# A change to a kernel

A Trainium2 kernel in Tile for eight cores. Each change is traced through the code before it is run; then its result is given, and at the end why.

## The inputs

From the reference program:

~~~python
kernel_name = 'mk_prb_d1_jaxref_r4_aa847f'
_drawn_inputs = setup_float32
def setup_float32(seed: int=0):
    np.random.seed(seed)
    _w = jnp.asarray
    def _L0_attn_setup():
        import jax, jax.numpy as jnp
        import numpy as np
        import math
        THETA = 500.0
        SCALE = 1.0
        NUM_HEADS = 16
        def apply_rope(t, theta=THETA, scale=SCALE):
            D = t.shape[-1]
            L = t.shape[-2]
            half = D // 2
            freqs = 1.0 / theta ** (jnp.arange(half, dtype=jnp.float32) / half)
            angles = scale * jnp.arange(L, dtype=jnp.float32)[:, None] * freqs[None, :]
            cos = jnp.cos(angles)
            sin = jnp.sin(angles)
            t1, t2 = (t[..., :half], t[..., half:])
            return jnp.concatenate([t1 * cos - t2 * sin, t1 * sin + t2 * cos], axis=-1)
        key = jax.random.key(0)
        k1, k2, k3 = jax.random.split(key, 3)
        B, L, Dm = (2, 1024, 256)
        x = jax.random.normal(k1, (B, L, Dm), dtype=jnp.float32)
        w_qkv = jax.random.normal(k2, (Dm, 3 * Dm), dtype=jnp.float32) * (1.0 / math.sqrt(Dm))
        b_qkv = jnp.zeros((3 * Dm,), dtype=jnp.float32)
        w_out = jax.random.normal(k3, (Dm, Dm), dtype=jnp.float32) * (1.0 / math.sqrt(Dm))
        b_out = jnp.zeros((Dm,), dtype=jnp.float32)
        return {'x': x, 'w_qkv': w_qkv, 'b_qkv': b_qkv, 'w_out': w_out, 'b_out': b_out}
    _L0_attn_in = _L0_attn_setup()
    def _L0_ffn_setup():
        import jax, jax.numpy as jnp
        import numpy as np
        B, S, D, T = (4, 1024, 256, 8)
        key = jax.random.key(0)
        k1, k2, k3, k4 = jax.random.split(key, 4)
        x = jax.random.normal(k1, (B, S, D), dtype=jnp.float32)
        tile_sigs = jax.random.normal(k2, (T, D), dtype=jnp.float32)
        bound = 1.0 / np.sqrt(D)
        W = jax.random.uniform(k3, (T, D, D), minval=-bound, maxval=bound, dtype=jnp.float32)
        b = jax.random.uniform(k4, (T, D), minval=-bound, maxval=bound, dtype=jnp.float32)
        return {'x': x, 'tile_sigs': tile_sigs, 'W': W, 'b': b}
    _L0_ffn_in = _L0_ffn_setup()
    _d = {'L0_attn_x': _L0_attn_in['x'], 'L0_attn_w_qkv': _L0_attn_in['w_qkv'], 'L0_attn_b_qkv': _L0_attn_in['b_qkv'], 'L0_attn_w_out': _L0_attn_in['w_out'], 'L0_attn_b_out': _L0_attn_in['b_out'], 'L0_ffn_tile_sigs': _L0_ffn_in['tile_sigs'], 'L0_ffn_W': _L0_ffn_in['W'], 'L0_ffn_b': _L0_ffn_in['b']}
    _x0 = _d['L0_attn_x']
    _d['L0_attn_x'] = jax.random.normal(jax.random.fold_in(jax.random.key(0), 1), (2, 2048, 256), dtype=_x0.dtype)
    del _x0
    return _d
def setup_float32(seed=0):
    import zlib
    import numpy as np
    out = dict(_drawn_inputs(seed))
    spreads = {'L0_attn_b_qkv': (0.0, 0.1), 'L0_attn_b_out': (0.0, 0.1)}
    factors = {}
    for name, (base, spread) in spreads.items():
        noise = np.random.default_rng([zlib.crc32(name.encode()), seed]).standard_normal(out[name].shape)
        drawn = base * np.exp(spread * noise) if base else spread * noise
        out[name] = jnp.asarray(drawn.astype(out[name].dtype))
    for name, factor in factors.items():
        out[name] = (out[name] * factor).astype(out[name].dtype)
    return out
def setup_inputs():
    return {k: jnp.asarray(v).astype(jnp.bfloat16) for k, v in setup_float32(0).items()}
~~~

## The kernel

This version passes the check below.

~~~python
import numpy as np
import ml_dtypes
from contextlib import ExitStack
import concourse.bass as bass
import concourse.tile as tile
from concourse import mybir
from concourse.replica_groups import get_cc_xor_peer_info
dt = mybir.dt
A = mybir.AluOpType
AF = mybir.ActivationFunctionType
BF = dt.bfloat16
F32 = dt.float32
PSUM = bass.MemoryType.PSUM
ET = mybir.EngineType
L = 2048
D = 256
H = 16
NCH = 4
QB = 256
SAFE = 57600.0
BLK = ((0, 256), (256, 128), (384, 128))
NB = len(BLK)
def input_shard_spec():
    return {"L0_attn_x": ("core_a", None, None)}
def _rope_table():
    half = 8
    freqs = (1.0 / np.float32(500.0) ** (np.arange(half, dtype=np.float32) / np.float32(half))).astype(np.float32)
    ang = (np.arange(L, dtype=np.float32)[:, None] * freqs[None, :]).astype(np.float32)
    cos, sin = np.cos(ang), np.sin(ang)
    i = np.arange(128) % 8
    blk = (np.arange(128) % 32) // 8
    tab = np.empty((NCH, 128, 512), np.float32)
    for g in range(NCH):
        tok = np.concatenate([g * 512 + 4 * np.arange(128) + j for j in range(4)])
        c, s = cos[tok].T[i], sin[tok].T[i]
        b = blk[:, None]
        tab[g] = np.where(b < 2, c, np.where(b == 2, s, -s))
    return tab.astype(ml_dtypes.bfloat16)
def _rope_sum():
    m = np.zeros((128, 128), np.float32)
    for s in range(4):
        for i in range(8):
            for ob, ibs in ((0, (0, 3)), (1, (1, 2)), (2, (1, 2)), (3, (0, 3))):
                for ib in ibs:
                    m[32 * s + 8 * ib + i, 32 * s + 8 * ob + i] = 1.0
    return m.astype(ml_dtypes.bfloat16)
def kernel(tc, ins, outs):
    nc = tc.nc
    x = ins["L0_attn_x"][0]
    wqkv = ins["L0_attn_w_qkv"]
    bqkv = ins["L0_attn_b_qkv"]
    wout = ins["L0_attn_w_out"]
    bout = ins["L0_attn_b_out"]
    sigs = ins["L0_ffn_tile_sigs"]
    W = ins["L0_ffn_W"]
    fb = ins["L0_ffn_b"]
    out = outs[0]
    tk_d = nc.inline_tensor(_rope_table(), name="ropetab")
    cm = np.zeros((128, 416), np.float32)
    cm[:, 0:128] = np.eye(128)
    cm = cm.astype(ml_dtypes.bfloat16)
    even = (np.arange(128) // 32) % 2 == 0
    cm[:, 128:256] = _rope_sum() * even
    cm[:, 256:384] = _rope_sum() * ~even
    cm[:, 384:416] = (np.arange(128)[:, None] // 32) == (np.arange(32)[None, :] % 4)
    cm_d = nc.inline_tensor(cm, name="cmats")
    im = np.zeros((128, 16), np.float32)
    im[:, 0:8] = np.arange(8)
    im[:, 8] = np.arange(128) % 32 >= 16
    im[:, 10] = 1e-5
    for h in range(4):
        im[:, 12 + h] = np.arange(128) // 32 == h
    iota_d = nc.inline_tensor(im, name="iota8")
    with ExitStack() as es:
        cp = es.enter_context(tc.tile_pool(name="const", bufs=1))
        wk = es.enter_context(tc.tile_pool(name="work", bufs=2))
        pp = es.enter_context(tc.tile_pool(name="pbuf", bufs=7))
        ps = es.enter_context(tc.tile_pool(name="ps", bufs=2, space=PSUM))
        pa = es.enter_context(tc.tile_pool(name="pa", bufs=2, space=PSUM))
        pacc = es.enter_context(tc.tile_pool(name="pacc", bufs=1, space=PSUM))
        def aux(shape=(128, 512), dtype=F32):
            return pa.tile(list(shape), dtype, name="aux", tag="aux")
        es.enter_context(tc.manual_schedule(engines={ET.PE, ET.DVE, ET.Pool, ET.Activation}))
        pid = nc.sync.partition_id()
        xs = [cp.tile([128, 4, D], BF, name=f"xs{g}") for g in range(NCH)]
        tk = [cp.tile([128, 512], BF, name=f"tk{g}") for g in range(NCH)]
        chunk = [(pid + g) % 4 for g in range(NCH)]
        def load_x(g):
            nc.sync.dma_start(out=xs[g][:], in_=x[bass.ds(chunk[g] * 512, 512), :].rearrange("(p j) d -> p j d", j=4))
        def load_tk(g):
            nc.sync.dma_start(out=tk[g][:], in_=tk_d[bass.ds(chunk[g], 1), :, :][0])
        cmt = cp.tile([128, 416], BF, name="cmt")
        ident = cmt[:, 0:128]
        rsum = [cmt[:, 128:256], cmt[:, 256:384]]
        bones = cmt[:, 384:416]
        wq_s = cp.tile([128, 2, 768], BF, name="wq_s")
        bq1 = cp.tile([1, 768], BF, name="bq1")
        im_s = cp.tile([128, 16], F32, name="im_s")
        iota = im_s[:, 0:8]
        load_x(0)
        nc.scalar.dma_start(out=wq_s[:, :, 0:512], in_=wqkv[:, 0:512].rearrange("(c p) n -> p c n", p=128))
        nc.scalar.dma_start(out=bq1[:], in_=bqkv[:].unsqueeze(0))
        nc.scalar.dma_start(out=im_s[:], in_=iota_d[:, :])
        nc.scalar.dma_start(out=cmt[:], in_=cm_d[:, :])
        load_tk(0)
        nc.sync.dma_start(out=wq_s[:, :, 512:768], in_=wqkv[:, 512:768].rearrange("(c p) n -> p c n", p=128))
        warm = cp.tile([128, 512], BF, name="warm")
        nc.vector.memset(warm[:], 1.0)
        ones = cp.tile([128, 128], BF, name="ones_s")
        nc.vector.memset(ones[:], 1.0)
        mhalf = cp.tile([128, 4], F32, name="mhalf")
        nc.gpsimd.memset(mhalf[:], -0.5)
        for g in range(1, NCH):
            load_x(g)
            load_tk(g)
        sg_s = cp.tile([8, D], BF, name="sg_s")
        nc.sync.dma_start(out=sg_s[:], in_=sigs[:, :])
        wo = cp.tile([128, 2, D], BF, name="wo")
        nc.sync.dma_start(out=wo[:], in_=wout[:, :].rearrange("(c p) n -> p c n", p=128))
        w2 = cp.tile([128, 2, 8, D], BF, name="w2")
        for c in range(2):
            nc.sync.dma_start(out=w2[:, c], in_=W[:, c * 128:(c + 1) * 128, :].rearrange("t p e -> p t e"))
        fb9 = cp.tile([128, D], BF, name="fb9")
        ohx = cp.tile([128, 4, 128], BF, name="ohx")
        ohT = cp.tile([128, 4, 128], BF, name="ohT")
        bo1 = cp.tile([1, D], BF, name="bo1")
        vt = [cp.tile([128, 4, H, 32], BF, name=f"vt{g}") for g in range(NCH)]
        kT = [cp.tile([128, 4, 512], BF, name=f"kT{g}") for g in range(NCH)]
        qza = cp.tile([128, 4, 2, 512], BF, name="qza")
        xnT = [cp.tile([128, 2, 512], BF, name=f"xnT{g}") for g in range(NCH)]
        mv0 = cp.tile([128, 4, 2], F32, name="mv0")
        bcol = cp.tile([128, 8], F32, name="bcol")
        wE = cp.tile([128, 2, 2, H, 2, 16], BF, name="wE")
        bE = cp.tile([1, 2, H, 2, 16], BF, name="bE")
        def dup_view(t, off):
            return t[:, off:off + 256].rearrange("p (h i) -> p h i", h=H).unsqueeze(2).to_broadcast([t.shape[0], H, 2, 16])
        for w in range(2):
            nc.gpsimd.tensor_copy(bE[:, w], dup_view(bq1, 256 * w))
        wEf = wE[:].rearrange("p c w h a i -> p c w (h a i)")
        bEf = bE[:].rearrange("p w h a i -> p w (h a i)")
        xnb = [cp.tile([128, 4, D], BF, name=f"xnb{g}") for g in range(NCH)]
        def ln_stats(g, js, mv):
            st = wk.tile([128, 4, 6], F32, name="st")
            for j in js:
                nc.vector.bn_stats(st[:, j], xs[g][:, j])
            for j in js:
                nc.vector.bn_aggr(mv[:, j], st[:, j])
        def ln_pool(g, js, mv):
            a, b = js[0], js[-1] + 1
            n = b - a
            ve = wk.tile([128, 4], F32, name="ve")
            nc.gpsimd.tensor_scalar(ve[:, 0:n], mv[:, a:b, 1], 1.0, 1e-5, A.mult, A.add)
            rstd = wk.tile([128, 4], F32, name="rstd")
            nc.gpsimd.tensor_tensor(rstd[:, 0:n], ve[:, 0:n], mhalf[:, 0:n], A.pow)
            nm = wk.tile([128, 4], F32, name="nm")
            nc.gpsimd.tensor_tensor(nm[:, 0:n], mv[:, a:b, 0], rstd[:, 0:n], A.mult)
            nc.gpsimd.tensor_scalar(nm[:, 0:n], nm[:, 0:n], -1.0, 0.0, A.mult, A.add)
            for i, j in enumerate(js):
                nc.gpsimd.tensor_scalar(xnb[g][:, j], xs[g][:, j], rstd[:, i:i + 1], nm[:, i:i + 1], A.mult, A.add)
        mvg = {g: cp.tile([128, 4, 2], F32, name=f"mvg{g}") for g in range(1, NCH)}
        def ln_steps(g):
            out = [lambda j=j: ln_stats(g, (j,), mvg[g]) for j in range(4)]
            out.append(lambda: (ln_pool(g, range(4), mvg[g]), vones(g)))
            return out
        def transp(dst, src, js):
            n = len(js)
            tp = aux((128, 2, n, 128), BF)
            for c in range(2):
                for i, j in enumerate(js):
                    nc.tensor.transpose(tp[:, c, i], src[:, j, c * 128:(c + 1) * 128], ident)
            nc.vector.tensor_copy(dst[:, :, js[0] * 128:(js[-1] + 1) * 128], tp[:].rearrange("p c j t -> p c (j t)"))
        def proj_k(g, c, t0=0, t1=512):
            kp = aux((128, t1 - t0))
            for dc in range(2):
                nc.tensor.matmul(kp[:], wEf[:, dc, 1, 128 * c:128 * (c + 1)], xnT[g][:, dc, t0:t1], start=dc == 0, stop=dc == 1)
            nc.vector.scalar_tensor_tensor(kT[g][:, c, t0:t1], kp[:], bcol[:, 4 + c:5 + c], tk[g][:, t0:t1], A.add, A.mult)
        qub = {}
        def proj_q(c, b):
            t0, t1 = b * QB, (b + 1) * QB
            qp = aux((128, QB))
            for dc in range(2):
                nc.tensor.matmul(qp[:], wEf[:, dc, 0, 128 * c:128 * (c + 1)], xnT[0][:, dc, t0:t1], start=dc == 0, stop=dc == 1)
            qub[c, b] = cp.tile([128, QB], BF, name=f"qu{c}_{b}")
            nc.vector.scalar_tensor_tensor(qub[c, b][:], qp[:], bcol[:, c:c + 1], tk[0][:, t0:t1], A.add, A.mult)
        def rope_q(c, b, fast=False):
            t0, t1 = b * QB, (b + 1) * QB
            q2 = aux((128, 2, QB))
            for u in range(2):
                nc.tensor.matmul(q2[:, u], rsum[u], qub[c, b][:], start=True, stop=True)
            if fast:
                nc.vector.tensor_copy(qza[:, c, 0, t0:t1], q2[:, 0])
                nc.scalar.copy(qza[:, c, 1, t0:t1], q2[:, 1])
            else:
                nc.vector.tensor_copy(qza[:, c, :, t0:t1], q2[:])
        def proj_v(g, jp):
            vp = aux((128, 2, 256))
            for jj in range(2):
                j = 2 * jp + jj
                for dc in range(2):
                    nc.tensor.matmul(vp[:, jj], xnT[g][:, dc, j * 128:(j + 1) * 128], wq_s[:, dc, 512:768], start=dc == 0, stop=dc == 1)
            (nc.scalar.copy if g == 0 else nc.vector.tensor_copy)(vt[g][:, 2 * jp:2 * jp + 2, :, 0:16], vp[:].rearrange("p j (h i) -> p j h i", h=H))
        def vones(g):
            nc.gpsimd.memset(vt[g][:, :, :, 16:32], 1.0)
        def bias_cols():
            bp = aux((128, 8))
            for w in range(2):
                for c in range(4):
                    nc.tensor.matmul(bp[:, 4 * w + c:4 * w + c + 1], bEf[:, w, 128 * c:128 * (c + 1)], ones[0:1, 0:1], start=True, stop=True)
            nc.vector.tensor_copy(bcol[:], bp[:])
        base = cp.tile([128, 4, D], F32, name="base")
        oh = cp.tile([128, 4, 8], F32, name="oh")
        sT = cp.tile([128, 2, 8], BF, name="sT")
        xT = cp.tile([128, 2, 512], BF, name="xT")
        nmean = cp.tile([128, 4], F32, name="nmean")
        ssum = cp.tile([128, 8], F32, name="ssum")
        sgn = cp.tile([8, D], BF, name="sgn")
        sgl = cp.tile([8, D], BF, name="sgl")
        def ffn_init():
            nc.gpsimd.memset(fb9[:], 0.0)
            nc.gpsimd.memset(ohx[:], 0.0)
            nc.gpsimd.memset(ohx[:, :, 0:1], 1.0)
            nc.sync.dma_start(out=fb9[1:9, :], in_=fb[:, :])
            nc.sync.dma_start(out=bo1[:], in_=bout[:].unsqueeze(0))
            nc.vector.tensor_scalar(sgn[:], sg_s[:], 0.0, None, A.is_gt)
            nc.vector.tensor_scalar(sgl[:], sg_s[:], 0.0, None, A.is_lt)
            nc.vector.tensor_tensor(sgn[:], sgn[:], sgl[:], A.subtract)
        def ffn_sign():
            sp = aux((128, 2, 8), BF)
            for c in range(2):
                nc.tensor.transpose(sp[:, c], sgn[:, c * 128:(c + 1) * 128], ident[0:8, 0:8])
            nc.vector.tensor_copy(sT[:], sp[:])
        scr = cp.tile([128, 4, 8], F32, name="scr")
        m8 = cp.tile([128, 4, 8], F32, name="m8")
        i8 = cp.tile([128, 4, 8], dt.uint32, name="i8")
        fi = cp.tile([128, 4], F32, name="fi")
        def route_a():
            rp = aux((128, 5, 8))
            for c in range(2):
                nc.tensor.matmul(rp[:, 4], ones[:], sT[:, c], start=c == 0, stop=c == 1)
            for j in range(4):
                for c in range(2):
                    nc.tensor.matmul(rp[:, j], xT[:, c, j * 128:(j + 1) * 128], sT[:, c], start=c == 0, stop=c == 1)
            nc.vector.tensor_copy(ssum[:], rp[:, 4])
            nc.vector.tensor_scalar(nmean[:], mv0[:, :, 0], -1.0, None, A.mult)
            for j in range(4):
                nc.vector.scalar_tensor_tensor(scr[:, j], ssum[:], nmean[:, j:j + 1], rp[:, j], A.mult, A.add)
        def route_b():
            for j in range(4):
                nc.vector.max_with_indices(m8[:, j], i8[:, j], scr[:, j])
        def route_c():
            nc.vector.tensor_copy(fi[:], i8[:, :, 0])
            for j in range(4):
                nc.vector.tensor_scalar(oh[:, j], iota, fi[:, j:j + 1], None, A.is_equal)
            nc.vector.tensor_copy(ohx[:, :, 1:9], oh[:])
        def ffn_oht():
            op = aux((128, 4, 128), BF)
            for j in range(4):
                nc.tensor.transpose(op[:, j], ohx[:, j], ident)
            nc.vector.tensor_copy(ohT[:], op[:])
        def ffn_part(j, q):
            yp = aux((128, 2, 256))
            for dc in range(2):
                nc.tensor.matmul(yp[:], xnT[0][:, dc, j * 128:(j + 1) * 128], w2[:, dc, 2 * q:2 * q + 2], start=dc == 0, stop=dc == 1)
            for u in range(2):
                t = 2 * q + u
                prev = xs[0][:, j] if t == 0 else base[:, j]
                nc.vector.scalar_tensor_tensor(base[:, j], yp[:, u], oh[:, j, t:t + 1], prev, A.mult, A.add)
        bvc = cp.tile([128, 2], BF, name="bvc")
        def out_bias_a():
            bvp = aux((128, 2))
            for c in range(2):
                nc.tensor.matmul(bvp[:, c:c + 1], bq1[:, 512 + 128 * c:640 + 128 * c], ones[0:1, 0:1], start=True, stop=True)
            nc.vector.tensor_copy(bvc[:], bvp[:])
        def out_bias_b():
            bop = aux((1, 256))
            for c in range(2):
                nc.tensor.matmul(bop[:], bvc[:, c:c + 1], wo[:, c], start=c == 0, stop=c == 1)
            nc.vector.tensor_tensor(fb9[0:1, :], bop[:], bo1[:], A.add)
        def tiles_of(qn, jp):
            return (2 * jp, 2 * jp + 1) if qn == 256 else (0, 1, 2, 3)
        def attn_unit(b, g, c, jp, sp):
            q0, qn = BLK[b]
            sc = ps.tile([128, 1024], F32, name="slot", tag="slot")
            for t, j in enumerate(tiles_of(qn, jp)):
                for r in range(2):
                    nc.tensor.matmul(
                        sc[:, r * 512 + t * qn:r * 512 + (t + 1) * qn],
                        kT[g][64 * r:64 * r + 64, c, j * 128:(j + 1) * 128],
                        qza[64 * r:64 * r + 64, c, sp, q0:q0 + qn],
                        start=True, stop=True, tile_position=(64 * r, 0))
            p = pp.tile([128, 1024], BF, name="pexp")
            nc.scalar.activation(p[:], sc[:], AF.Exp, scale=0.25)
            return p
        def attn_pv(acc, p2, b, g, c, jp):
            qn = BLK[b][1]
            for t, j in enumerate(tiles_of(qn, jp)):
                for s in range(4):
                    u = s // 2
                    nc.tensor.matmul(
                        acc[32 * s:32 * s + 32, c * qn:(c + 1) * qn],
                        vt[g][:, j, 4 * c + s],
                        p2[s % 2][:, u * 512 + t * qn:u * 512 + (t + 1) * qn],
                        start=(g == 0 and j == 0 and c * qn % 512 == 0),
                        stop=(g == NCH - 1 and j == 3),
                        tile_position=(0, 32 * s), skip_group_check=True)
        oN = {}
        aSb = {}
        def grab(acc, b, c):
            qn = BLK[b][1]
            aSb[b, c] = cp.tile([128, qn], BF, name=f"aS{b}_{c}")
            nc.vector.tensor_copy(aSb[b, c][:], acc[:, c * qn:(c + 1) * qn])
        def norm_c(b, *cs):
            nh = BLK[b][1] // 128
            n = len(cs)
            tp = aux((128, n, nh, 128), BF)
            for i, c in enumerate(cs):
                for h in range(nh):
                    nc.tensor.transpose(tp[:, i, h], aSb[b, c][:, h * 128:(h + 1) * 128], ident)
            rl = wk.tile([128, n, nh, 4], F32, name="rl")
            if cs[0] == 0:
                oN[b] = cp.tile([128, nh, 4, 4, 16], BF, name=f"oN{b}")
            tv = tp[:].rearrange("p n h (s e) -> p (n h s) e", s=4)
            rv_ = rl[:].rearrange("p n h s -> p (n h s)")
            nc.vector.reciprocal(rv_, tv[:, :, 16])
            for i, c in enumerate(cs):
                nc.vector.tensor_tensor(oN[b][:, :, c], tp[:, i].rearrange("p h (s e) -> p h s e", s=4)[:, :, :, 0:16],
                                        rl[:, i].unsqueeze(3).to_broadcast([128, nh, 4, 16]), A.mult)
        oT = {}
        def back_t(b, *ccs):
            nh = BLK[b][1] // 128
            n = len(ccs)
            tp = aux((128, n, nh, 128), BF)
            for i, cc in enumerate(ccs):
                for h in range(nh):
                    nc.tensor.transpose(tp[:, i, h], oN[b][:, h, 2 * cc:2 * cc + 2].rearrange("p c s i -> p (c s i)"), ident)
            if ccs[0] == 0:
                oT[b] = cp.tile([128, 2, nh, 128], BF, name=f"oT{b}")
            nc.vector.tensor_copy(oT[b][:, ccs[0]:ccs[-1] + 1], tp[:])
        res = [cp.tile([128, qn // 128, D], BF, name=f"res{b}") for b, (q0, qn) in enumerate(BLK)]
        recv = [cp.tile([128, 8, qn // 128 * D], BF, name=f"recv{b}") for b, (q0, qn) in enumerate(BLK)]
        ov = out.rearrange("b l d -> (b l) d").rearrange("(r p j) d -> p r j d", r=8, j=4)
        opt = {}
        def out_pre(b, last=False):
            t0, nh = BLK[b][0] // 128, BLK[b][1] // 128
            if last:
                o2 = ps.tile([128, 1024], F32, name="slot", tag="slot")
                opt[b] = [o2[:, 0:256]]
            else:
                o2 = aux((128, nh, 256))
                opt[b] = [o2[:, t] for t in range(nh)]
            for t in range(nh):
                nc.tensor.matmul(opt[b][t], ohT[:, t0 + t], fb9[:], start=True, stop=False)
                for cc in range(2):
                    nc.tensor.matmul(opt[b][t], fbT[b][:, cc, t], wo[:, cc], start=False, stop=False)
                nc.tensor.matmul(opt[b][t], oT[b][:, 0, t], wo[:, 0], start=False, stop=False)
                if not last:
                    nc.tensor.matmul(opt[b][t], oT[b][:, 1, t], wo[:, 1], start=False, stop=True)
        def out_fin(b, last=False):
            t0, nh = BLK[b][0] // 128, BLK[b][1] // 128
            if last:
                nc.tensor.matmul(opt[b][0], oT[b][:, 1, 0], wo[:, 1], start=False, stop=True)
            for t in range(nh):
                nc.vector.tensor_tensor(res[b][:, t], opt[b][t], base[:, t0 + t], A.add)
        fbT = [cp.tile([128, 2, qn // 128, 128], BF, name=f"fbT{b}") for b, (q0, qn) in enumerate(BLK)]
        sq = [cp.tile([128, 4, 512], BF, name=f"sq{g}") for g in range(NCH + 1)]
        nrm = cp.tile([128, NCH + 1], F32, name="nrm")
        kmx = cp.tile([128, 1], F32, name="kmx")
        okc = cp.tile([128, 1], BF, name="okc")
        cnt = cp.tile([1, 1], dt.int32, name="cnt")
        def square_k(g):
            for c in range(4):
                nc.gpsimd.tensor_tensor(sq[g][:, c], kT[g][:, c], kT[g][:, c], A.mult)
        def square_q(b):
            for c in range(4):
                nc.gpsimd.tensor_tensor(sq[NCH][:, c, b * QB:(b + 1) * QB], qub[c, b][:], qub[c, b][:], A.mult)
        def bound(i):
            bp = aux()
            for c in range(4):
                nc.tensor.matmul(bp[32 * c:32 * c + 32, :], bones, sq[i][:, c], start=True, stop=True,
                                 tile_position=(0, 32 * c), skip_group_check=True)
            nc.vector.reduce_max(nrm[:, i:i + 1], bp[:], axis=mybir.AxisListType.X)
        def bound_ok():
            nc.vector.reduce_max(kmx[:], nrm[:, 0:NCH], axis=mybir.AxisListType.X)
            nc.vector.tensor_scalar(okc[:], nrm[:, NCH:NCH + 1], kmx[:], SAFE, A.mult, A.is_le)
        def bound_count():
            fp = aux((1, 1))
            nc.tensor.matmul(fp[:], okc[:], ones[:, 0:1], start=True, stop=True)
            nc.vector.tensor_copy(cnt[:], fp[:])
        def true_max_path(live_p, live_acc):
            fbN = cp.tile([128, 4, 16, 16], BF, name="fbN")
            ks = cp.tile([128, 4, 512], BF, name="ks")
            vs = cp.tile([128, 16, 32], BF, name="vs")
            qs = cp.tile([128, 128], BF, name="qs")
            pT = cp.tile([128, 16, 128], BF, name="pT")
            m2 = cp.tile([128, 4], F32, name="m2")
            with tc.For_i(0, 4) as c:
                with tc.For_i(0, 4) as hs:
                    with tc.For_i(0, 4) as i:
                        for g in range(NCH):
                            nc.scalar.copy(ks[:, g], kT[g][:, bass.ds(c, 1), :][:, 0])
                            nc.vector.tensor_copy(vs[:, 4 * g:4 * g + 4], vt[g][:, :, bass.ds(c * 4 + hs, 1), :][:, :, 0])
                        nc.vector.tensor_tensor(qs[:], qza[:, bass.ds(c, 1), 0, bass.ds(i * 128, 128)][:, 0],
                                                qza[:, bass.ds(c, 1), 1, bass.ds(i * 128, 128)][:, 0], A.add)
                        nc.vector.tensor_scalar(qs[:], qs[:], im_s[:, bass.ds(hs + 12, 1)], None, A.mult)
                        sl = [ps.tile([128, 1024], F32, name="slot", tag="slot") for _ in range(2)]
                        for g in range(NCH):
                            nc.tensor.matmul(sl[g // 2][:, (g % 2) * 512:(g % 2 + 1) * 512], qs[:], ks[:, g], start=True, stop=True)
                        for k in range(2):
                            nc.vector.reduce_max(m2[:, k:k + 1], sl[k][:], axis=mybir.AxisListType.X)
                        nc.vector.reduce_max(m2[:, 2:3], m2[:, 0:2], axis=mybir.AxisListType.X)
                        nc.vector.tensor_scalar(m2[:, 3:4], m2[:, 2:3], -0.25, None, A.mult)
                        for k in range(2):
                            pe = wk.tile([128, 8, 128], BF, name="pe")
                            nc.scalar.activation(pe[:].rearrange("p k t -> p (k t)"), sl[k][:], AF.Exp, bias=m2[:, 3:4], scale=0.25)
                            tp = aux((128, 8, 128), BF)
                            for t in range(8):
                                nc.tensor.transpose(tp[:, t], pe[:, t], ident)
                            nc.vector.tensor_copy(pT[:, 8 * k:8 * k + 8], tp[:])
                        ov_ = aux((128, 32))
                        for t in range(16):
                            nc.tensor.matmul(ov_[:], pT[:, t], vs[:, t], start=t == 0, stop=t == 15)
                        rl = wk.tile([128, 1], F32, name="rlf")
                        nc.vector.reciprocal(rl[:], ov_[:, 16:17])
                        nc.vector.tensor_scalar(fbN[:, bass.ds(i, 1), bass.ds(c * 4 + hs, 1), :][:, 0, 0], ov_[:, 0:16], rl[:], None, A.mult)
            for b, (q0, qn) in enumerate(BLK):
                nh = qn // 128
                tp = aux((128, 2, nh, 128), BF)
                for cc in range(2):
                    for h in range(nh):
                        nc.tensor.transpose(tp[:, cc, h], fbN[:, q0 // 128 + h, 8 * cc:8 * cc + 8].rearrange("p a i -> p (a i)"), ident)
                nc.vector.tensor_copy(fbT[b][:], tp[:])
            nc.vector.memset(qza[:], 0.0)
            for c in range(4):
                nc.vector.tensor_scalar(aSb[0, c][:], warm[:, 0:256], im_s[:, 8:9], None, A.mult)
            for g in range(NCH):
                nc.vector.memset(vt[g][:, :, :, 0:16], 0.0)
            for p in live_p:
                nc.vector.memset(p[:], 1.0)
            nc.vector.tensor_scalar(live_acc, warm[:], im_s[:, 8:9], None, A.mult)
        def send(b):
            t0, nh = BLK[b][0] // 128, BLK[b][1] // 128
            with tc.collective(replica_groups=[list(range(8))], shared_outs=[recv[b][:]], sems=1, stream=f"s{b}") as cc:
                for arm in tc.SwitchCoreId([ET.Pool, ET.SP]):
                    rank = arm.logical % 8
                    node = arm.node_id_4
                    if rank:
                        peer = get_cc_xor_peer_info(arm.logical, rank, node_id_4=node)
                        cc.remote_dma(recv[b][:, rank], res[b][:].rearrange("p t d -> p (t d)"), remote_sem=cc.sems[0],
                                      pid=peer.peer_pid, routing_id=peer.peer_routing_id, dma_engine_mask=peer.peer_dma_mask)
                    else:
                        cc.wait_entry_barrier(synchronizes=[])
                        nc.sync.dma_start(out=ov[:, 0, t0:t0 + nh, :], in_=res[b][:])
                        tot = 0
                        for r in range(1, 8):
                            tot += bin(get_cc_xor_peer_info(arm.logical + r, r, node_id_4=node).peer_dma_mask).count("1")
                        cc.wait_inc(cc.sems[0], tot, acquire=[recv[b][:]])
                        nc.sync.dma_start(out=ov[:, 1:8, t0:t0 + nh, :],
                                          in_=recv[b][:, 1:8].rearrange("p r (t d) -> p r t d", t=nh))
        def warm_up(n):
            wp = aux()
            for _ in range(n):
                nc.tensor.matmul(wp[:], warm[:, 0:128], warm[:], start=True, stop=True)
        sd2 = wk.tile([128, 4], F32, name="sd2")
        nc.scalar.activation(sd2[:, 0:1], warm[:, 0:1], AF.Sqrt)
        warm_up(13)
        for dc in range(2):
            nc.vector.tensor_copy(wE[:, dc, 0], dup_view(wq_s[:, dc], 0))
            nc.scalar.copy(wE[:, dc, 1], dup_view(wq_s[:, dc], 256))
        ln_stats(0, (0, 1), mv0)
        sd = wk.tile([128, 4], F32, name="sd")
        rs0 = wk.tile([128, 4], F32, name="rs0")
        nc.scalar.activation(sd[:, 0:2], mv0[:, 0:2, 1], AF.Sqrt, bias=im_s[:, 10:11])
        ln_stats(0, (2,), mv0)
        def norm0(js):
            nc.vector.reciprocal(rs0[:, js[0]:js[-1] + 1], sd[:, js[0]:js[-1] + 1])
            for j in js:
                nc.vector.tensor_scalar(xnb[0][:, j], xs[0][:, j], mv0[:, j, 0:1], rs0[:, j:j + 1], A.subtract, A.mult)
        norm0((0, 1))
        ln_stats(0, (3,), mv0)
        nc.scalar.activation(sd[:, 2:4], mv0[:, 2:4, 1], AF.Sqrt, bias=im_s[:, 10:11])
        nc.scalar.activation(sd2[:, 2:3], warm[:, 0:1], AF.Exp)
        bias_cols()
        warm_up(2)
        transp(xnT[0], xnb[0], (0, 1))
        ln_stats(1, (0,), mvg[1])
        warm_up(2)
        proj_q(0, 0)
        proj_k(0, 0, 0, 256)
        rope_q(0, 0, True)
        warm_up(1)
        norm0((2, 3))
        vones(0)
        steps = []
        steps.append(lambda: transp(xnT[0], xnb[0], (2, 3)))
        steps.append(lambda: proj_k(0, 0, 256, 512))
        steps.append(lambda: proj_q(1, 0))
        steps.append(lambda: proj_k(0, 1, 0, 256))
        steps.append(lambda: rope_q(1, 0))
        steps.append(lambda: proj_v(0, 0))
        steps.append(lambda: proj_k(0, 1, 256, 512))
        steps.append(lambda: proj_q(2, 0))
        steps.append(lambda: (proj_v(0, 1), rope_q(2, 0)))
        steps.append(lambda: proj_k(0, 2))
        steps.append(lambda: proj_q(3, 0))
        steps.append(lambda: (rope_q(3, 0), proj_k(0, 3)))
        doubles = [(b, g, c, jp) for b in range(NB) for g in range(NCH) for c in range(4) for jp in range(BLK[b][1] // 128)]
        pend = []
        acc = {}
        def acc_of(b):
            if b == 0:
                if 0 not in acc:
                    acc[0] = pacc.tile([128, 1024], F32, name="acc")
                return acc[0]
            if 1 not in acc:
                acc[1] = pacc.tile([128, 1024], F32, name="acc")
            return acc[1][:, 512 * (b - 1):512 * b]
        def retire(item):
            p2, dd = item
            b, g, c, jp = dd
            attn_pv(acc_of(b), p2, *dd)
            if g == NCH - 1 and tiles_of(BLK[b][1], jp)[-1] == 3:
                return lambda: grab(acc_of(b), b, c)
            return None
        units = [(n, sp) for n in range(len(doubles)) for sp in range(2)]
        sched = {}
        def at(u, *fs):
            sched.setdefault(u, []).extend(fs)
        for i in range(16):
            for _ in range((1, 3, 2, 2)[i] if i < 4 else 1):
                if steps:
                    at(i, steps.pop(0))
        at(0, ln_steps(1)[1])
        at(1, ln_steps(1)[2])
        at(3, *ln_steps(1)[3:])
        for g, us in ((2, (12, 14, 16, 18, 18)), (3, (26, 28, 30, 32, 32))):
            for u, f in zip(us, ln_steps(g)):
                at(u, f)
        for g, us in ((1, (11, 13, 15, 21, 25, 17, 19)), (2, (23, 27, 33, 37, 41, 31, 35)), (3, (39, 43, 47, 51, 53, 45, 49))):
            at(us[0], lambda g=g: transp(xnT[g], xnb[g], range(4)))
            for c in range(4):
                at(us[1 + c], lambda g=g, c=c: proj_k(g, c))
            for jp in range(2):
                at(us[5 + jp], lambda g=g, jp=jp: proj_v(g, jp))
        at(20, ffn_init)
        at(29, lambda: transp(xT, xs[0], range(4)))
        at(32, ffn_sign)
        at(34, route_a)
        at(38, route_b)
        at(40, route_c)
        at(42, ffn_oht)
        at(55, lambda: proj_q(0, 1))
        for cn in range(4):
            at(57 + 2 * cn, lambda c=cn: rope_q(c, 1), (lambda c=cn: proj_q(c + 1, 1)) if cn < 3 else out_bias_a)
        at(64, out_bias_b)
        at(68, bound_count)
        def ffn_at(j, us):
            for q, u in enumerate(us):
                at(u, lambda q=q: ffn_part(j, q))
        ffn_at(0, (65, 67, 69, 71))
        ffn_at(1, (73, 81, 83, 85))
        ffn_at(2, (91, 93, 95, 99))
        ffn_at(3, (107, 109, 111, 113))
        at(75, lambda: norm_c(0, 0, 1))
        at(77, lambda: norm_c(0, 2, 3))
        at(79, lambda: back_t(0, 0, 1))
        at(87, lambda: out_pre(0))
        at(89, lambda: (out_fin(0), send(0)))
        at(97, lambda: norm_c(1, 0, 1))
        at(101, lambda: norm_c(1, 2, 3))
        at(103, lambda: back_t(1, 0, 1))
        at(105, lambda: (out_pre(1), out_fin(1), send(1)))
        at(125, lambda: norm_c(2, 0))
        at(127, lambda: norm_c(2, 1))
        at(19, lambda: square_k(0))
        at(33, lambda: square_k(1))
        at(42, lambda: square_k(2))
        at(43, lambda: square_q(0))
        at(54, lambda: square_k(3))
        at(61, lambda: square_q(1))
        at(36, lambda: bound(0))
        at(44, lambda: bound(1))
        at(54, lambda: bound(2))
        at(64, lambda: bound(3))
        at(66, lambda: bound(4), bound_ok)
        at(0, lambda: [nc.gpsimd.memset(t[:], 0.0) for t in fbT])
        def keep_warm():
            wp = aux()
            nc.tensor.matmul(wp[:], warm[:, 0:128], warm[:], start=True, stop=True)
        cur = None
        for un, (n, sp) in enumerate(units):
            dd = doubles[n]
            b, g, c, jp = dd
            p = attn_unit(b, g, c, jp, sp)
            fin = None
            if sp == 0:
                cur = p
                if len(pend) > 1:
                    fin = retire(pend.pop(0))
            else:
                pend.append(((cur, p), dd))
            if fin:
                fin()
            for f in sched.get(un, ()):
                f()
            if sp == 1 and un not in sched and un - 1 not in sched:
                keep_warm()
            if un == 73:
                rv = nc.values_load(cnt[0:1, 0:1], min_val=0, max_val=128)
                with tc.If(rv < 128, preferred_fallthrough_block=False):
                    true_max_path([t for pr, _ in pend for t in pr], acc_of(1))
        retire(pend.pop(0))()
        back_t(2, 0)
        out_pre(2, True)
        norm_c(2, 2)
        retire(pend.pop(0))()
        norm_c(2, 3)
        back_t(2, 1)
        out_fin(2, True)
        send(2)
~~~

## The check

Each version is built for the chip and then run in the instruction-level simulator with its race detector on. The run must end, and the outputs must be finite and agree with the reference within bounds. A version can fail by a data race, a semaphore race, a deadlock, NaN or inf, wrong values, a read of memory that it has not written, or a refusal by the build. The simulator fills memory that was never written with NaN and refuses most reads of bytes that still belong to an earlier tile. Tile gives a tile its slot at its first write; tiles of one tag take their slots in the order in which the code first writes them, while other ready work may be reordered; a deadlock over slots is found when the kernel is built.

## Change 1, to the kernel above

~~~diff
--- before.py
+++ after.py
@@ -97,7 +97,9 @@
         bq1 = cp.tile([1, 768], BF, name="bq1")
         im_s = cp.tile([128, 16], F32, name="im_s")
         iota = im_s[:, 0:8]
-        load_x(0)
+        for hx in range(2):
+            nc.sync.dma_start(out=xs[0][:, 2 * hx:2 * hx + 2],
+                              in_=x[bass.ds(chunk[0] * 512, 512), :].rearrange("(p j) d -> p j d", j=4)[:, 2 * hx:2 * hx + 2])
         nc.scalar.dma_start(out=wq_s[:, :, 0:512], in_=wqkv[:, 0:512].rearrange("(c p) n -> p c n", p=128))
         nc.scalar.dma_start(out=bq1[:], in_=bqkv[:].unsqueeze(0))
         nc.scalar.dma_start(out=im_s[:], in_=iota_d[:, :])
@@ -198,7 +200,7 @@
                 j = 2 * jp + jj
                 for dc in range(2):
                     nc.tensor.matmul(vp[:, jj], xnT[g][:, dc, j * 128:(j + 1) * 128], wq_s[:, dc, 512:768], start=dc == 0, stop=dc == 1)
-            (nc.scalar.copy if g == 0 else nc.vector.tensor_copy)(vt[g][:, 2 * jp:2 * jp + 2, :, 0:16], vp[:].rearrange("p j (h i) -> p j h i", h=H))
+            nc.vector.tensor_copy(vt[g][:, 2 * jp:2 * jp + 2, :, 0:16], vp[:].rearrange("p j (h i) -> p j h i", h=H))
         def vones(g):
             nc.gpsimd.memset(vt[g][:, :, :, 16:32], 1.0)
         def bias_cols():
@@ -482,27 +484,13 @@
         bias_cols()
         warm_up(2)
         transp(xnT[0], xnb[0], (0, 1))
-        ln_stats(1, (0,), mvg[1])
         warm_up(2)
+        norm0((2, 3))
         proj_q(0, 0)
         proj_k(0, 0, 0, 256)
+        transp(xnT[0], xnb[0], (2, 3))
         rope_q(0, 0, True)
-        warm_up(1)
-        norm0((2, 3))
         vones(0)
-        steps = []
-        steps.append(lambda: transp(xnT[0], xnb[0], (2, 3)))
-        steps.append(lambda: proj_k(0, 0, 256, 512))
-        steps.append(lambda: proj_q(1, 0))
-        steps.append(lambda: proj_k(0, 1, 0, 256))
-        steps.append(lambda: rope_q(1, 0))
-        steps.append(lambda: proj_v(0, 0))
-        steps.append(lambda: proj_k(0, 1, 256, 512))
-        steps.append(lambda: proj_q(2, 0))
-        steps.append(lambda: (proj_v(0, 1), rope_q(2, 0)))
-        steps.append(lambda: proj_k(0, 2))
-        steps.append(lambda: proj_q(3, 0))
-        steps.append(lambda: (rope_q(3, 0), proj_k(0, 3)))
         doubles = [(b, g, c, jp) for b in range(NB) for g in range(NCH) for c in range(4) for jp in range(BLK[b][1] // 128)]
         pend = []
         acc = {}
@@ -525,13 +513,17 @@
         sched = {}
         def at(u, *fs):
             sched.setdefault(u, []).extend(fs)
-        for i in range(16):
-            for _ in range((1, 3, 2, 2)[i] if i < 4 else 1):
-                if steps:
-                    at(i, steps.pop(0))
-        at(0, ln_steps(1)[1])
-        at(1, ln_steps(1)[2])
-        at(3, *ln_steps(1)[3:])
+        bn = ln_steps(1)
+        at(0, lambda: proj_k(0, 0, 256, 512), lambda: proj_q(1, 0))
+        at(1, lambda: proj_k(0, 1, 0, 256), lambda: rope_q(1, 0, True), bn[0])
+        at(2, lambda: proj_v(0, 0), bn[1])
+        at(3, lambda: proj_k(0, 1, 256, 512), bn[2])
+        at(4, lambda: proj_q(2, 0), bn[3], bn[4])
+        at(5, lambda: proj_k(0, 2))
+        at(6, lambda: rope_q(2, 0), lambda: proj_v(0, 1))
+        at(7, lambda: proj_q(3, 0))
+        at(8, lambda: rope_q(3, 0))
+        at(9, lambda: proj_k(0, 3))
         for g, us in ((2, (12, 14, 16, 18, 18)), (3, (26, 28, 30, 32, 32))):
             for u, f in zip(us, ln_steps(g)):
                 at(u, f)
@@ -556,19 +548,20 @@
         def ffn_at(j, us):
             for q, u in enumerate(us):
                 at(u, lambda q=q: ffn_part(j, q))
-        ffn_at(0, (65, 67, 69, 71))
-        ffn_at(1, (73, 81, 83, 85))
-        ffn_at(2, (91, 93, 95, 99))
-        ffn_at(3, (107, 109, 111, 113))
-        at(75, lambda: norm_c(0, 0, 1))
-        at(77, lambda: norm_c(0, 2, 3))
-        at(79, lambda: back_t(0, 0, 1))
-        at(87, lambda: out_pre(0))
-        at(89, lambda: (out_fin(0), send(0)))
-        at(97, lambda: norm_c(1, 0, 1))
-        at(101, lambda: norm_c(1, 2, 3))
-        at(103, lambda: back_t(1, 0, 1))
-        at(105, lambda: (out_pre(1), out_fin(1), send(1)))
+        ffn_at(0, (65, 67, 69, 75))
+        at(77, lambda: norm_c(0, 0, 1))
+        at(79, lambda: norm_c(0, 2, 3))
+        at(81, lambda: back_t(0, 0, 1))
+        ffn_at(1, (83, 85, 87, 89))
+        at(91, lambda: out_pre(0))
+        at(93, lambda: (out_fin(0), send(0)))
+        ffn_at(2, (95, 97, 99, 101))
+        at(103, lambda: norm_c(1, 0, 1))
+        at(105, lambda: norm_c(1, 2, 3))
+        at(107, lambda: back_t(1, 0, 1))
+        at(109, lambda: out_pre(1))
+        at(111, lambda: (out_fin(1), send(1)))
+        ffn_at(3, (113, 115, 117, 119))
         at(125, lambda: norm_c(2, 0))
         at(127, lambda: norm_c(2, 1))
         at(19, lambda: square_k(0))
~~~

### Trace

1. Hunks in order.
 - The load of `xs[0]` is split in two DMAs on `nc.sync`, rows `2*hx:2*hx+2`.
 - `proj_v` always evacuates by `nc.vector.tensor_copy` into `vt[g][..., 0:16]`.
 - The prologue drops `ln_stats(1, (0,), ...)` and one `warm_up`, moves `norm0((2, 3))` up, and puts `transp(xnT[0], xnb[0], (2, 3))` before `rope_q(0, 0, True)`. The list `steps` goes.
 - The early `at(...)` table for units 0 to 9 is rewritten, covering `kT[0]`, `qza`, `vt[0]`, `mvg[1]` and `xnb[1]`.
 - The late table moves `ffn_part`, `norm_c`, `back_t`, `out_pre`, `out_fin` and `send`.

2. Split load. Each half takes `x[...]` as p j d with j in 0:2, then 2:4, into `xs[0][:, 0:2]` and `xs[0][:, 2:4]`. Shapes are [128, 2, 256] on both sides, and the two halves cover all four j. Readers such as `bn_stats(st[:, j], xs[g][:, j])` come later in the code, so Tile puts the waits in. Closed.

3. Vector evacuation. `vp` is PSUM fp32 and `vt[0]` is SBUF bf16; one PSUM input and an SBUF output are legal for VectorE. The same line already ran on Vector for g of 1 to 3.

4. Prologue. Does `norm0((2, 3))` have its input? `nc.scalar.activation(sd[:, 2:4], ...)` stands before it, and `ln_stats(0, (3,), mv0)` before that. `transp(..., (2, 3))` reads `xnb[0][:, 2]` and `[:, 3]`, which that `norm0` writes. `proj_q(0, 0)` reads tokens 0:256 of `xnT[0]`, from the first `transp`.
 The `aux` tag has two slots: q takes one, k the other, the transpose the first again, and rope the second. Each is freed by the Vector copy that precedes the next reuse in code, so no cycle forms.

5. Keys and queries, units 0 to 12. Doubles n for b=0 run g, c, jp, two units each.
 - Unit 0 (c=0, jp=0) reads kT tokens 0:256 and `qza` c=0, both from the prologue.
 - Unit 2 (c=0, jp=1) reads tokens 256:512, from `proj_k(0, 0, 256, 512)` at 0.
 - Unit 4 (c=1, jp=0) needs `proj_k(0, 1, 0, 256)` and `rope_q(1, 0, True)`, both at 1; its `proj_q(1, 0)` is at 0.
 - Unit 6 (c=1, jp=1) needs `proj_k(0, 1, 256, 512)`, at 3.
 - Unit 8 (c=2) needs `proj_k(0, 2)` at 5 and `rope_q(2, 0)` at 6.
 - Unit 12 (c=3) needs 7, 8 and 9.
 All scores have their operands in time.

6. Values. Which unit first reads `vt[0]` for each j? The loop calls `attn_unit`, then on sp=0 `if len(pend) > 1: fin = retire(pend.pop(0))`, and only afterwards `for f in sched.get(un, ()): f()`.
 - Unit 1 appends n=0; pend has 1. Unit 2: length 1, no retire. Unit 3 appends n=1; pend has 2.
 - Unit 4: retires n=0, jp=0, tiles (0, 1). `proj_v(0, 0)` ran at unit 2. Good.
 - Unit 5 appends n=2; pend is [1, 2].
 - Unit 6: retires n=1 = (0, 0, 0, 1). `tiles_of(256, 1)` gives (2, 3), so `attn_pv` issues matmuls on `vt[0][:, 2, 0..3]` and `vt[0][:, 3, 0..3]`.
 - After that, still in unit 6, the table runs `rope_q(2, 0)` and then `proj_v(0, 1)`, the first writer of `vt[0][:, 2:4, :, 0:16]`.

7. Could something else have written those bytes? `vones(0)` writes only `vt[g][:, :, :, 16:32]`. `proj_v(0, 0)` writes `2 * jp:2 * jp + 2`, that is j 0 and 1. The memset in `true_max_path` comes after unit 73. `vt[0]` is a const tile with its own name, so nothing earlier fills columns 0:16 for j 2 and 3.
 The old list emitted 1, 3, 2, 2 and 1 steps for units 0 to 4, which put `proj_v(0, 1)` at unit 4, ahead of the read at unit 6. The new table is two units later.

8. Could reordering rescue it? `manual_schedule` names PE, so the PV matmuls precede the projection matmuls in PE's order. The Trainium skill's page on TensorE says matmuls start and complete in program order. The copy that would fill `vt[0]` depends on `vp`, written by PE after the PV matmuls, and by code order it is a write after the read. So the read comes first on every schedule. The bytes hold the simulator's NaN fill, which the matmul would multiply into `acc` rows 32s to 32s+15, columns 0:256.

9. LayerNorm of chunk 1. `bn[0]` to `bn[4]` sit at units 1, 2, 3, 4 and 4 in order; `transp(xnT[1], ...)` is at 11 and `vones(1)` is in `bn[4]`. Chunk 1's values are first read at the retire of n=8, unit 20; `proj_v(1, ...)` is at 17 and 19. In order.

10. Late table. Block 0's grabs are at units 54, 58, 62 and 66; `norm_c(0, ...)` at 77 and 79 is after them and after the branch at 73 that rewrites `aSb[0, c]`. `back_t` at 81 and `out_pre(0)` at 91 follow. `out_fin(0)` at 93 reads `base` j 0 and 1, finished at 75 and 89.
 Block 1's grabs are at 92, 94, 96 and 98; `norm_c` at 103 and 105, `back_t` at 107. `out_fin(1)` at 111 reads `base` j=2, finished at 101. `ffn_part(3, ...)` ends at 119, before `out_fin(2, True)`.
 `opt[0]` lives from 91 to 93 and `opt[1]` from 109 to 111, with no other `aux` user between. Nothing is misplaced.

11. Weighing. The one fault is step 6, and it is certain: at unit 6 the PV matmuls for tiles 2 and 3 of chunk 0 read value columns not yet written. NaN would follow in the accumulator, but it descends from that read, so the unwritten read is expected to be met first.

Verdict before the run: it reads memory that it has not written, or goes out of bounds (chance of passing: 3 in 100).

### Result

The version read memory that it had not written, or went out of bounds.

~~~text
concourse.bass_interp.WorkerFailure: Worker process crashed during simulation: 1 (exit code 1), 2 (exit code 1), 3 (exit code 1), 4 (exit code 1), 5 (exit code 1), 6 (exit code 1), 7 (exit code 1), 8 (exit code 1)
Worker 1 raised RuntimeError: Attempt to read data for sbuf tensor vt0_159 (id: 28) accessed memory that's partially uninitialized
(The other workers' errors are in this exception's `raised`, and on stderr.)
~~~

## Trying a fix

Step 6 found this fault: the `vt0_159` of the message is `vt[0]`, still uninitialized for tiles 2 and 3 in columns 0:16 at unit 6. `proj_v(0, 1)` must be emitted by unit 5. Unit 5 is chosen, since it holds only `proj_k(0, 2)` and leaves unit 4 alone.

~~~diff
--- before.py
+++ after.py
@@ -520,6 +520,6 @@
         at(3, lambda: proj_k(0, 1, 256, 512), bn[2])
         at(4, lambda: proj_q(2, 0), bn[3], bn[4])
-        at(5, lambda: proj_k(0, 2))
-        at(6, lambda: rope_q(2, 0), lambda: proj_v(0, 1))
+        at(5, lambda: proj_k(0, 2), lambda: proj_v(0, 1))
+        at(6, lambda: rope_q(2, 0))
         at(7, lambda: proj_q(3, 0))
         at(8, lambda: rope_q(3, 0))
~~~

Unit 5's functions are emitted before unit 6 retires (0, 0, 0, 1), so all of `vt[0]` is written before it is read. `xnT[0]` is complete from the prologue, and the Vector copy frees the `aux` slot without needing later PE work. `rope_q(2, 0)` still precedes unit 8. No tile is added. The late table traces in order: grabs, norms, `base` and sends. The remaining risk is a fault hidden behind this early read. Chance of passing: 93 in 100.

The patched version passed the check.

The run confirms that the reported read is gone and that the check finds no fault behind it; the patched version was not run on a chip. The patch cures the fault: `proj_v(0, 1)` now precedes the retire that reads its tiles. It gives up the spacing of at most one projection in each of units 1 to 9 (unit 0 already issued two), since unit 5 now issues two; moving `proj_k(0, 2)` to unit 6 as well would restore it, still ahead of its first read at unit 8.

## Why change 1 failed

The rule comes from the check, which fails a read of memory never written: every part of a tile that a matmul takes must have been written and, where its own core writes that tile, by an instruction that the code emits before it, so that the read is ordered after that write. The starting kernel's `steps` list kept to this. A chip would be harmed (not run): the matmul would take leftover SBUF bytes as values into `acc`, with the projection later in PE's order.

The trace in hindsight. Step 6 decided it, with step 7 ruling out other writers. Step 4 has a false phrase: "Each is freed by the Vector copy". In `rope_q(0, 0, True)` the second half of `q2` is evacuated by `nc.scalar.copy`, so that slot needs both copies; no cycle follows. Step 8 took the effect of `manual_schedule` partly on trust, since no printed line defines it, but code order alone already makes the late copy a write after the read. The patched version's pass agrees with steps 2 to 5, 9 and 10 in the simulator, the late table among them, though no run tested those hunks alone.

To carry over. When hand-placed steps of a software pipeline are moved between units, list for each separately written part of a tile the unit of its first write and of its first read, and within one unit check which the loop body issues first, the retire or the scheduled steps.
